# A change to a kernel

A Trainium2 kernel in raw Bass. Each change is traced through the code before it is run; then its result is given, and at the end why.

## The inputs

From the reference program:

~~~python
kernel_name = 'mk_rec_standalone_d1_rec_r8_5995a4'
~~~

The reference program's inputs, by name, type and shape:

~~~text
r_x: int32 [512, 39]
L0_rec_emb: float32 [39000, 16]
L0_rec_sen_w1: float32 [39, 39]
L0_rec_sen_b1: float32 [39]
L0_rec_sen_w2: float32 [39, 39]
L0_rec_sen_b2: float32 [39]
L0_rec_Wb1: float32 [16, 16]
L0_rec_Wb2: float32 [16, 16]
L0_rec_mw0: float32 [400, 23712]
L0_rec_mb0: float32 [400]
L0_rec_g0: float32 [400]
L0_rec_be0: float32 [400]
L0_rec_mw1: float32 [400, 400]
L0_rec_mb1: float32 [400]
L0_rec_g1: float32 [400]
L0_rec_be1: float32 [400]
L0_rec_mw2: float32 [400, 400]
L0_rec_mb2: float32 [400]
L0_rec_g2: float32 [400]
L0_rec_be2: float32 [400]
L0_rec_mw3: float32 [1, 400]
L0_rec_mb3: float32 [1]
~~~

## The kernel

This version passes the check below.

~~~python
import numpy as np
import concourse.bass as bass
from concourse import mybir
from contextlib import ExitStack
BATCH, FIELDS, CHANNELS, ROWS_PER_FIELD = 512, 39, 16, 1000
HIDDEN = 400
EPS = 1e-5
P = 128
BT = BATCH // P
SLOTS = P // CHANNELS
BLOCKS = -(-FIELDS // SLOTS)
LAST = BLOCKS - 1
WIDTH = [min(SLOTS, FIELDS - SLOTS * j) for j in range(BLOCKS)]
ROWS = [CHANNELS * w for w in WIDTH]
PAIRS = FIELDS * (FIELDS - 1) // 2
OC = 4
CH = HIDDEN // OC
PICKED = 10
GATHERED = [len([f for f in range(SLOTS * j, SLOTS * j + WIDTH[j]) if f >= PICKED]) for j in range(BLOCKS)]
X_CHUNKS = [(0, 4), (4, 8), (8, 10)]
TR, TT = 125, 8
PARTS = 3
TMAX = 4
PER_STEP = {1: 4, 2: 2, 3: 1, 4: 1}
def branch_steps():
    steps = [("diag", 0, 0), ("rot", 1, 0), ("rot", 1, 1), ("diag", 1, 0)]
    steps += [("rot", 2, k) for k in range(4)] + [("diag", 2, 0)]
    steps += [("rot", 3, k) for k in range(8)] + [("diag", 3, 0)]
    steps += [("rot", 4, k) for k in range(7)] + [("diag", 4, 0)]
    return steps
def step_tiles(kind, J, k):
    w = WIDTH[J]
    if kind == "rot":
        per = PER_STEP[J]
        return [[(SLOTS * I + a, SLOTS * J + (a + r) % w) for a in range(SLOTS)]
                for r in range(per * k, per * k + per) for I in range(J)]
    tiles = [[tuple(sorted((SLOTS * J + a, SLOTS * J + (a + r) % w))) for a in range(w)] for r in (1, 2, 3)]
    if J in (1, 3):
        tiles.append([(SLOTS * b + a, SLOTS * b + a + 4) for b in (J - 1, J) for a in range(4)])
    return tiles
STEPS = branch_steps()
NSTEP = len(STEPS)
TILES = [len(step_tiles(*s)) for s in STEPS]
STEP_ROWS = [ROWS[J] if kind == "diag" else P for kind, J, _ in STEPS]
NB = 2
def section(kind, J):
    return STEPS.index((kind, J, 0))
BESIDE_PE, BESIDE_ACT, BESIDE_DVE = {}, {}, {}
def beside(plan, after, *work):
    plan.setdefault(after, []).append(work)
def place_block(br, J, turn, lag=1):
    beside(BESIDE_PE, turn, "turn", br, J)
    beside(BESIDE_ACT, turn + lag, "turn", br, J)
    beside(BESIDE_PE, turn + lag, "project", br, J)
    beside(BESIDE_ACT, turn + 2 * lag, "project", br, J)
GATE_AFTER = 16
for pair in range(PICKED // 2):
    if pair == SLOTS // 2:
        beside(BESIDE_PE, -1, "turn", 0, 0)
    beside(BESIDE_PE, -1, "pick", pair)
beside(BESIDE_PE, -1, "project", 0, 0)
beside(BESIDE_ACT, -1, "turn", 0, 0)
beside(BESIDE_ACT, -1, "project", 0, 0)
place_block(0, 1, -1, 0)
place_block(0, 2, 1)
place_block(0, 3, 5)
place_block(0, 4, 11)
beside(BESIDE_DVE, GATE_AFTER - 1, "gate", 0)
for stage in range(4):
    beside(BESIDE_PE, GATE_AFTER + stage, "gate", stage)
    if stage < 3:
        beside(BESIDE_ACT, GATE_AFTER + stage + 1, "gate", stage)
for J in range(BLOCKS):
    beside(BESIDE_DVE, GATE_AFTER + 4 + J, "gate", 3, J)
    place_block(1, J, GATE_AFTER + 5 + J)
def walk(work_beside):
    out, n = [(*w,) for w in work_beside.get(-1, [])], 0
    while n < NB * NSTEP:
        count = 1
        while (n + count) % NSTEP and STEPS[(n + count) % NSTEP][:2] == STEPS[n % NSTEP][:2] \
                and n + count - 1 not in work_beside:
            count += 1
        if count > 2 and count % 2:
            count -= 1
        out.append(("run", n, count))
        n += count
        if n - 1 in work_beside:
            out += work_beside[n - 1]
    return out
def over_run(engine, first, count, body):
    if count <= 2:
        for i in range(count):
            body(i, (first + i) % 2)
        return
    with engine.Fori(0, count, 2) as i:
        for h in range(2):
            body(i + h, (first + h) % 2)
def last_diag(n):
    return max([m for m in range(n) if STEPS[m % NSTEP][0] == "diag"], default=-2)
def operand_dmas(kind, J):
    return 1 if kind == "rot" else 7 + 4 * (J in (1, 3))
def operand_count(n):
    return sum(16 * operand_dmas(*STEPS[m % NSTEP][:2]) for m in range(n + 1) if m % 2 == n % 2)
def build(nc, x_in, xt_in, emb_in, sen_w_in, sen_b_in, wb_in, w0_in, w12_in, w3_in, b3_in, affine_in, y_out):
    fp32, fp32r, i32 = mybir.dt.float32, mybir.dt.float32r, mybir.dt.int32
    bf16, fp16 = mybir.dt.bfloat16, mybir.dt.float16
    ALU = mybir.AluOpType
    ACT = mybir.ActivationFunctionType
    AX = mybir.AxisListType
    scratch = nc.dram_tensor("blocks", (NB, BLOCKS, 3 * P, BATCH), fp32, kind="Internal").ap()
    w0_at, off = [], 0
    for br in range(NB):
        for m in range(NSTEP):
            w0_at.append(off)
            off += STEP_ROWS[m] * TILES[m] * HIDDEN
    ctx = ExitStack()
    with ctx:
        def sb(name, shape, dt=fp32):
            return ctx.enter_context(nc.sbuf_tensor(name, shape, dt))
        def sem(name):
            return ctx.enter_context(nc.semaphore(name))
        index = sb("index", [P, BT, FIELDS], i32)
        field_base = sb("field_base", [P, BT, FIELDS], i32)
        table_row = sb("table_row", [P, BT * FIELDS], i32)
        rows_b = sb("rows_b", [P, BT, FIELDS * CHANNELS])
        ident = sb("ident", [P, P])
        sen_w = sb("sen_w", [FIELDS, 2, FIELDS])
        sen_b = sb("sen_b", [FIELDS, 2])
        wb_diag = sb("wb_diag", [P, NB, P])
        w3 = sb("w3", [CH, OC])
        b3 = sb("b3", [1, 1])
        affine = sb("affine", [CH, 9, OC])
        zmax = sb("zmax", [P, BT * FIELDS])
        gate_t = sb("gate_t", [FIELDS, 3, BATCH])
        emb_t = sb("emb_t", [P, 2, BATCH])
        proj_t = sb("proj_t", [P, NB, BLOCKS, BATCH])
        opA = sb("opA", [P, TMAX, BATCH])
        opB = sb("opB", [P, 2, TMAX, BATCH])
        feat = sb("feat", [P, 2, TMAX, BATCH])
        feat_hi = sb("feat_hi", [P, 2, TMAX, BATCH], fp32r)
        feat_lo = sb("feat_lo", [P, 2, TMAX, BATCH], fp32r)
        w_raw = sb("w_raw", [P, 2, TMAX, HIDDEN])
        w_hi = sb("w_hi", [P, 2, TMAX, HIDDEN], fp32r)
        w_lo = sb("w_lo", [P, 2, TMAX, HIDDEN], fp32r)
        h0_b = opB[:, 0, :, 0:HIDDEN]
        x_all = [a.bitcast(i32) for a in (feat[:, 0, :, :], feat[:, 1, :, :], proj_t[:, 1, 0:2, :])]
        x_half = sb("x_half", [P, PICKED, BATCH], fp16)
        w_raw_flat = w_raw[0:TR, :, :, :].rearrange("p s t o -> p (s t o)")
        table = w_raw_flat[:, 0:PICKED * P]
        rest = w_raw_flat[:, PICKED * P:2 * PICKED * P]
        parts = sb("parts", [TR, PICKED, TT, PARTS, CHANNELS], bf16)
        row_of = sb("row_of", [TR, TT], i32)
        row_ofs = sb("row_ofs", [TR, TT])
        onehot = [sb("onehot", [TR, TT, 2, BATCH], bf16)[:, :, :, :],
                  opB[0:TR, :, :, :].rearrange("p s t b -> p (s t b)").bitcast(bf16).rearrange(
                      "p (t h b) -> p t h b", h=2, b=BATCH)]
        by_field = lambda a: a.rearrange("p (f t e) -> p f t e", f=PICKED, t=TT)
        stats = sb("stats", [CH, OC, 6])
        mean_var = sb("mean_var", [CH, OC, 2])
        norm = sb("norm", [CH, 5, OC])
        eps = sb("eps", [CH, 1])
        unused = sb("unused", [CH, 1])
        y_sb = sb("y_sb", [1, BATCH])
        bank = [ctx.enter_context(nc.psum_tensor(f"bank{i}", [P, 512], fp32)) for i in range(8)]
        acc = bank[0:BT]
        emb_ps, proj_ps, gate_ps0, gate_ps1 = [bank[4], bank[6]], bank[5], bank[6], bank[7]
        index_in = sem("index_in")
        index_made = sem("index_made")
        gathered = [sem(f"gathered{j}") for j in range(BLOCKS)]
        xt_in_sem = [sem(f"xt_in{q}") for q in range(len(X_CHUNKS))]
        table_in = sem("table_in")
        row_of_made = sem("row_of_made")
        row_ofs_ready = sem("row_ofs_ready")
        x_half_ready = sem("x_half_ready")
        part_ready = sem("part_ready")
        rest_ready = sem("rest_ready")
        parts_ready = sem("parts_ready")
        onehot_ready = sem("onehot_ready")
        onehot_used = sem("onehot_used")
        picked = sem("picked")
        const_in = sem("const_in")
        wb_zero = sem("wb_zero")
        ident_made = sem("ident_made")
        eps_made = sem("eps_made")
        acc_done = sem("acc_done")
        embt_ps_ready = sem("embt_ps_ready")
        embt_ready = sem("embt_ready")
        proj_ps_ready = sem("proj_ps_ready")
        proj_ready = sem("proj_ready")
        v_stored = [sem(f"v_stored{j}") for j in range(BLOCKS)]
        p_stored = [sem(f"p_stored{j}") for j in range(BLOCKS)]
        w_in = [sem(f"w_in{s}") for s in range(2)]
        op_in = [sem(f"op_in{s}") for s in range(2)]
        feat_ready = sem("feat_ready")
        feat_hi_ready = sem("feat_hi_ready")
        feat_lo_ready = sem("feat_lo_ready")
        w_hi_ready = sem("w_hi_ready")
        w_lo_ready = sem("w_lo_ready")
        step_done = sem("step_done")
        z_ready = sem("z_ready")
        gate_ps_ready = sem("gate_ps_ready")
        gate_ready = sem("gate_ready")
        gated = sem("gated")
        h0_copied = sem("h0_copied")
        h_ready = sem("h_ready")
        dve_chain = sem("dve_chain")
        var_ready = sem("var_ready")
        root_ready = sem("root_ready")
        norm_ready = sem("norm_ready")
        act_hi_ready = sem("act_hi_ready")
        act_lo_ready = sem("act_lo_ready")
        act_ready = sem("act_ready")
        last_lo_ready = sem("last_lo_ready")
        y_ps_ready = sem("y_ps_ready")
        y_ready = sem("y_ready")
        y_stored = sem("y_stored")
        block = ctx.enter_context(nc.Block())
        @block.sync
        def _(sp):
            sp.dma_start(index[:, :, :], x_in.rearrange("(t p) f -> p t f", p=P)).then_inc(index_in, 16)
            def indices(q):
                a, b = X_CHUNKS[q]
                sp.dma_start(x_all[q][:, 0:b - a, :], xt_in[a:b, :].partition_broadcast(P)).then_inc(xt_in_sem[q], 16)
            indices(0)
            sp.dma_start(table.rearrange("p (f x) -> p f x", f=PICKED),
                         emb_in[0:PICKED * ROWS_PER_FIELD, :].rearrange(
                             "(f p t) e -> p f (t e)", f=PICKED, t=TT)).then_inc(table_in, 16)
            indices(1)
            indices(2)
            sp.wait_ge(wb_zero, 1)
            for br in range(NB):
                for a in range(SLOTS):
                    c = CHANNELS * a
                    sp.dma_start(wb_diag[c:c + CHANNELS, br, c:c + CHANNELS], wb_in[br, :, :]).then_inc(const_in, 16)
            sp.dma_start(sen_w[:, :, :], sen_w_in.rearrange("l k o -> k l o")).then_inc(const_in, 16)
            sp.dma_start(sen_b[:, :], sen_b_in).then_inc(const_in, 16)
            sp.dma_start(w3[:, :], w3_in).then_inc(const_in, 16)
            sp.dma_start(b3[:, :], b3_in).then_inc(const_in, 16)
            sp.dma_start(affine[:, :, :], affine_in).then_inc(const_in, 16)
            def weights(n, first, s, i):
                m = first % NSTEP
                size = STEP_ROWS[m] * TILES[m] * HIDDEN
                src = w0_in[bass.ds(w0_at[first] + i * size, size)].rearrange(
                    "(p x) -> p x", p=STEP_ROWS[m])
                dst = w_raw[0:STEP_ROWS[m], s, 0:TILES[m], :].rearrange("p t o -> p (t o)")
                sp.dma_start(dst, src).then_inc(w_in[s], 16)
            def slices(br, J, row, rows, count, step):
                a = scratch[br, J, bass.ds(row, rows), :]
                return bass.AP(a.tensor, a.offset, [a.ap[0], [step * BATCH, count], a.ap[-1]],
                               runtime_checks=a.runtime_checks)
            def operands(br, kind, J, k, s):
                if kind == "rot":
                    per = PER_STEP[J]
                    sp.dma_start(opB[:, s, 0:per, :], slices(br, J, k * (per * CHANNELS), P, per, CHANNELS)).then_inc(op_in[s], 16)
                    return
                R = ROWS[J]
                sp.dma_start(opB[0:R, s, 0:3, :], slices(br, J, R + CHANNELS, R, 3, CHANNELS)).then_inc(op_in[s], 16)
                for t, r in enumerate((1, 2, 3)):
                    c = CHANNELS * r
                    sp.dma_start(opA[0:R - c, t, :], scratch[br, J, 2 * R:3 * R - c, :]).then_inc(op_in[s], 16)
                    sp.dma_start(opA[R - c:R, t, :], scratch[br, J, R - c:R, :]).then_inc(op_in[s], 16)
                if J in (1, 3):
                    H = P // 2
                    for u, b in enumerate((J - 1, J)):
                        sp.dma_start(opA[H * u:H * u + H, 3, :], scratch[br, b, 2 * P:2 * P + H, :]).then_inc(op_in[s], 16)
                        sp.dma_start(opB[H * u:H * u + H, s, 3, :], scratch[br, b, H:P, :]).then_inc(op_in[s], 16)
            sp.wait_ge(parts_ready, 1)
            for _, n0, count in walk({}):
                br, m0 = divmod(n0, NSTEP)
                kind, J, k0 = STEPS[m0]
                def body(i, s):
                    if n0 >= 2:
                        sp.wait_ge(w_lo_ready, n0 + i - 1)
                    elif not isinstance(i, int) or n0 + i >= 2:
                        sp.wait_ge(w_lo_ready, n0 + i - 1)
                    weights(n0 + i, n0, s, i)
                    if kind == "diag" and last_diag(n0) == n0 - 1:
                        sp.wait_ge(feat_ready, n0)
                    elif n0 >= 2 or (isinstance(i, int) and n0 + i >= 2):
                        sp.wait_ge(feat_ready, n0 + i - 1)
                    sp.wait_ge(v_stored[J], 16 * (br + 1))
                    if kind == "diag":
                        sp.wait_ge(p_stored[J], 16 * (br + 1))
                    operands(br, kind, J, k0 + i, s)
                over_run(sp, n0, count, body)
            for layer in range(2):
                n = NB * NSTEP + layer
                sp.wait_ge(w_lo_ready, n - 1)
                sp.dma_start(w_raw[0:CH, n % 2, :, :], w12_in[:, OC * layer:OC * (layer + 1), :]).then_inc(w_in[n % 2], 16)
            sp.wait_ge(y_ready, 1)
            sp.dma_start(y_out, y_sb[:, :]).then_inc(y_stored, 16)
            sp.wait_ge(y_stored, 16)
        @block.gpsimd
        def _(pool):
            pool.iota(field_base[:, :, :], pattern=[[0, BT], [ROWS_PER_FIELD, FIELDS]], base=0,
                      channel_multiplier=0).then_inc(index_made, 1)
            pool.iota(row_of[:, :], pattern=[[1, TT]], base=0, channel_multiplier=TT).then_inc(row_of_made, 1)
            pool.wait_ge(ident_made, 1)
            pool.affine_select(out=ident[:, :], in_=ident[:, :], compare_op=ALU.not_equal, fill=1.0, base=0,
                               pattern=[[-1, P]], channel_multiplier=1).then_inc(ident_made, 1)
            pool.wait_ge(index_in, 16)
            pool.wait_ge(index_made, 1)
            pool.tensor_tensor(table_row[:, :].rearrange("p (f t) -> p t f", t=BT), index[:, :, :],
                               field_base[:, :, :], ALU.add).then_inc(index_made, 1)
            pool.wait_ge(index_made, 2)
            for j in range(BLOCKS):
                for f in range(max(SLOTS * j, PICKED), SLOTS * j + WIDTH[j]):
                    for t in range(BT):
                        pool.indirect_dma_start(
                            rows_b[:, t, CHANNELS * f:CHANNELS * (f + 1)], None, emb_in,
                            bass.IndirectOffsetOnAxis(ap=table_row[:, BT * f + t:BT * f + t + 1], axis=0),
                        ).then_inc(gathered[j], 16)
            for layer in range(2):
                for c in range(OC - 1):
                    pool.wait_ge(act_ready, OC * layer + c + 1)
                    pool.tensor_tensor(feat_lo[0:CH, layer, c, :], feat[0:CH, layer, c, :],
                                       feat_hi[0:CH, layer, c, :].bitcast(fp32), ALU.subtract).then_inc(act_lo_ready, 1)
                if layer == 0:
                    n = NB * NSTEP + 1
                    pool.wait_ge(w_hi_ready, n + 1)
                    pool.tensor_tensor(w_lo[0:CH, n % 2, :, :], w_raw[0:CH, n % 2, :, :],
                                       w_hi[0:CH, n % 2, :, :].bitcast(fp32), ALU.subtract).then_inc(w_lo_ready, 1)
        @block.scalar
        def _(act):
            def turn(br, J):
                m, R = br * BLOCKS + J, ROWS[J]
                act.wait_ge(embt_ps_ready, m + 1)
                if m >= 2:
                    o = m - 2
                    act.wait_ge(v_stored[o % BLOCKS], 16 * (o // BLOCKS + 1))
                    act.wait_ge(proj_ps_ready, o + 1)
                act.activation(emb_t[0:R, m % 2, :], emb_ps[m % 2][0:R, :], ACT.Copy).then_inc(embt_ready, 1)
                act.wait_ge(embt_ready, m + 1)
                act.dma_start(scratch[br, J, 0:2 * R, :].rearrange("(u r) b -> r u b", u=2),
                              emb_t[0:R, m % 2:m % 2 + 1, :].to_broadcast([R, 2, BATCH])).then_inc(v_stored[J], 16)
            def project(br, J):
                m, R = br * BLOCKS + J, ROWS[J]
                act.wait_ge(proj_ps_ready, m + 1)
                act.activation(proj_t[0:R, br, J, :], proj_ps[0:R, :], ACT.Copy).then_inc(proj_ready, 1)
                act.wait_ge(proj_ready, m + 1)
                act.dma_start(scratch[br, J, 2 * R:3 * R, :], proj_t[0:R, br, J, :]).then_inc(p_stored[J], 16)
            def gate(stage):
                act.wait_ge(gate_ps_ready, stage + 1)
                if stage == 0:
                    act.activation(gate_t[:, 0, :], gate_ps0[0:FIELDS, :], ACT.Copy).then_inc(gate_ready, 1)
                elif stage == 1:
                    act.activation(gate_t[:, 1, :], gate_ps1[0:FIELDS, :], ACT.Relu, bias=sen_b[:, 0:1]).then_inc(gate_ready, 1)
                elif stage == 2:
                    act.activation(gate_t[:, 2, :], gate_ps0[0:FIELDS, :], ACT.Relu, bias=sen_b[:, 1:2]).then_inc(gate_ready, 1)
            act.wait_ge(row_of_made, 1)
            act.activation(row_ofs[:, :], row_of[:, :], ACT.Copy).then_inc(row_ofs_ready, 1)
            def indices(q):
                act.wait_ge(xt_in_sem[q], 16)
                a, b = X_CHUNKS[q]
                act.activation(x_half[:, a:b, :], x_all[q][:, 0:b - a, :], ACT.Copy).then_inc(x_half_ready, 1)
            indices(0)
            act.wait_ge(table_in, 16)
            act.activation(parts[:, :, :, 0, :], by_field(table), ACT.Copy).then_inc(part_ready, 1)
            act.wait_ge(rest_ready, 1)
            act.activation(parts[:, :, :, 1, :], by_field(rest), ACT.Copy).then_inc(part_ready, 1)
            indices(1)
            indices(2)
            act.wait_ge(const_in, 16 * (NB * SLOTS + 5))
            beside_steps = {"turn": turn, "project": project, "gate": gate}
            for what, *args in walk(BESIDE_ACT):
                if what != "run":
                    beside_steps[what](*args)
                else:
                    n0, count = args
                    T, R = TILES[n0 % NSTEP], STEP_ROWS[n0 % NSTEP]
                    def body(i, s):
                        act.wait_ge(w_in[s], w_arrived(n0, i, s))
                        if n0 >= 2 or (isinstance(i, int) and n0 + i >= 2):
                            act.wait_ge(step_done, n0 + i - 1)
                        act.activation(w_hi[0:R, s, 0:T, :], w_raw[0:R, s, 0:T, :], ACT.Copy).then_inc(w_hi_ready, 1)
                        act.wait_ge(feat_ready, n0 + i + 1)
                        act.activation(feat_hi[0:R, s, 0:T, :], feat[0:R, s, 0:T, :], ACT.Copy).then_inc(feat_hi_ready, 1)
                    over_run(act, n0, count, body)
            def hidden_weights(layer):
                n = NB * NSTEP + layer
                act.wait_ge(w_in[n % 2], 16 * (n // 2 + 1))
                act.activation(w_hi[0:CH, n % 2, :, :], w_raw[0:CH, n % 2, :, :], ACT.Copy).then_inc(w_hi_ready, 1)
            act.wait_ge(step_done, NB * NSTEP - 1)
            hidden_weights(0)
            act.wait_ge(eps_made, 1)
            act.activation(unused[:, :], eps[:, :], ACT.Sqrt)
            for t in range(BT):
                act.wait_ge(acc_done, t + 1)
                act.activation(h0_b[:, t, :], acc[t][:, 0:HIDDEN], ACT.Copy).then_inc(h0_copied, 1)
            for layer in range(3):
                src = bank[4:8] if layer % 2 == 0 else bank[0:4]
                def root(c):
                    act.wait_ge(var_ready, OC * layer + c + 1)
                    if layer >= 1:
                        act.wait_ge(norm_ready, OC * (layer - 1) + c + 1)
                    act.activation(norm[:, 0, c:c + 1], mean_var[:, c, 1:2], ACT.Sqrt, bias=eps[:, :]).then_inc(root_ready, 1)
                root(0)
                for c in range(OC):
                    act.wait_ge(norm_ready, OC * layer + c + 1)
                    if layer < 2:
                        act.activation(feat_hi[0:CH, layer, c, :], src[c][0:CH, :], ACT.Relu,
                                       bias=norm[:, 4, c:c + 1], scale=norm[:, 1, c:c + 1]).then_inc(act_hi_ready, 1)
                        if c + 1 < OC:
                            root(c + 1)
                    act.activation(feat[0:CH, layer % 2, c, :], src[c][0:CH, :], ACT.Relu,
                                   bias=norm[:, 4, c:c + 1], scale=norm[:, 1, c:c + 1]).then_inc(act_ready, 1)
                    if layer == 2 and c + 1 < OC:
                        root(c + 1)
                if layer == 0:
                    hidden_weights(1)
            act.wait_ge(y_ps_ready, 1)
            act.activation(y_sb[:, :], bank[0][0:1, :], ACT.Identity, bias=b3[:, 0:1]).then_inc(y_ready, 1)
        @block.vector
        def _(dve):
            dve.memset(wb_diag[:, :, :], 0.0).then_inc(wb_zero, 1)
            dve.memset(ident[:, :], 0.0).then_inc(ident_made, 1)
            dve.memset(eps[:, :], EPS).then_inc(eps_made, 1)
            def compare(pair):
                if pair >= 2:
                    dve.wait_ge(onehot_used, pair - 1)
                for t in range(TT):
                    last = dve.tensor_scalar(onehot[pair % 2][:, t, :, :], x_half[0:TR, 2 * pair:2 * pair + 2, :],
                                             row_ofs[:, t:t + 1], None, ALU.is_equal)
                last.then_inc(onehot_ready, 1)
            def collect(first, count, pairs):
                dve.wait_ge(onehot_used, pairs)
                for t in range(BT):
                    dve.tensor_reduce(
                        rows_b[:, t, CHANNELS * first:CHANNELS * (first + count)].rearrange("p (f e) -> p f e", e=CHANNELS),
                        acc[t][:, PARTS * CHANNELS * first:PARTS * CHANNELS * (first + count)].rearrange(
                            "p (f q e) -> p f e q", q=PARTS, e=CHANNELS),
                        AX.X, ALU.add).then_inc(picked, 1)
            dve.wait_ge(row_ofs_ready, 1)
            dve.wait_ge(x_half_ready, 1)
            compare(0)
            dve.wait_ge(part_ready, 1)
            dve.tensor_tensor(by_field(rest), by_field(table), parts[:, :, :, 0, :], ALU.subtract).then_inc(rest_ready, 1)
            dve.wait_ge(part_ready, 2)
            dve.tensor_tensor(parts[:, :, :, 2, :], by_field(rest), parts[:, :, :, 1, :], ALU.subtract).then_inc(parts_ready, 1)
            compare(1)
            dve.wait_ge(x_half_ready, 2)
            compare(2)
            compare(3)
            dve.wait_ge(x_half_ready, 3)
            compare(4)
            collect(0, SLOTS, SLOTS // 2)
            collect(SLOTS, PICKED - SLOTS, PICKED // 2)
            def gate(stage, j=None):
                if stage == 0:
                    for j in range(1, BLOCKS):
                        dve.wait_ge(gathered[j], 16 * BT * GATHERED[j])
                    dve.tensor_reduce(zmax[:, :], rows_b[:, :, :].rearrange("p t (f e) -> p (t f) e", e=CHANNELS),
                                      AX.X, ALU.max).then_inc(z_ready, 1)
                if stage == 3:
                    dve.wait_ge(gate_ps_ready, 4)
                    dve.wait_ge(embt_ps_ready, BLOCKS)
                    w = WIDTH[j]
                    rows = rows_b[:, :, P * j:P * j + ROWS[j]].rearrange("p t (f e) -> p t f e", e=CHANNELS)
                    a = gate_ps1[:, 0:BT * FIELDS].rearrange("p (t f) -> p t f", t=BT)
                    a = a[:, :, SLOTS * j:SLOTS * j + w].unsqueeze(3).to_broadcast([P, BT, w, CHANNELS])
                    dve.tensor_tensor(rows, rows, a, ALU.mult).then_inc(gated, 1)
            def product(br, kind, J, n, s, T, R):
                dst = feat[0:R, s, 0:T, :]
                if kind == "diag":
                    a, b = opA[0:R, 0:T, :], opB[0:R, s, 0:T, :]
                elif J == 1:
                    a = proj_t[:, br, 0:1, :].to_broadcast([P, T, BATCH])
                    b = opB[:, s, 0:T, :]
                elif J == 2:
                    dst = dst.rearrange("p (r i) b -> p r i b", i=2)
                    a = proj_t[:, br, 0:2, :].unsqueeze(1).to_broadcast([P, 2, 2, BATCH])
                    b = opB[:, s, 0:2, :].unsqueeze(2).to_broadcast([P, 2, 2, BATCH])
                else:
                    a = proj_t[:, br, 0:J, :]
                    b = opB[:, s, 0:1, :].to_broadcast([P, T, BATCH])
                dve.tensor_tensor(dst, a, b, ALU.mult).then_inc(feat_ready, 1)
            for what, *args in walk(BESIDE_DVE):
                if what != "run":
                    gate(*args)
                    continue
                n0, count = args
                br, m0 = divmod(n0, NSTEP)
                kind, J, _ = STEPS[m0]
                T, R = TILES[m0], STEP_ROWS[m0]
                if kind == "rot":
                    dve.wait_ge(proj_ready, br * BLOCKS + J)
                def body(i, s):
                    def low_weights():
                        dve.wait_ge(w_hi_ready, n0 + i + 1)
                        dve.tensor_tensor(w_lo[0:R, s, 0:T, :], w_raw[0:R, s, 0:T, :],
                                          w_hi[0:R, s, 0:T, :].bitcast(fp32), ALU.subtract).then_inc(w_lo_ready, 1)
                    if n0 == 0:
                        low_weights()
                    dve.wait_ge(op_in[s], op_arrived(n0, i, s))
                    product(br, kind, J, n0 + i, s, T, R)
                    if n0 > 0:
                        low_weights()
                    dve.wait_ge(feat_hi_ready, n0 + i + 1)
                    dve.tensor_tensor(feat_lo[0:R, s, 0:T, :], feat[0:R, s, 0:T, :],
                                      feat_hi[0:R, s, 0:T, :].bitcast(fp32), ALU.subtract).then_inc(feat_lo_ready, 1)
                over_run(dve, n0, count, body)
            chain = [0]
            def link(ins):
                chain[0] += 1
                ins.then_inc(dve_chain, 1)
                dve.wait_ge(dve_chain, chain[0])
            dve.wait_ge(const_in, 16 * (NB * SLOTS + 5))
            n = NB * NSTEP
            dve.wait_ge(w_hi_ready, n + 1)
            dve.tensor_tensor(w_lo[0:CH, n % 2, :, :], w_raw[0:CH, n % 2, :, :],
                              w_hi[0:CH, n % 2, :, :].bitcast(fp32), ALU.subtract).then_inc(w_lo_ready, 1)
            for layer in range(3):
                src = bank[4:8] if layer % 2 == 0 else bank[0:4]
                def statistics(c):
                    dve.wait_ge(h_ready, OC * layer + c + 1)
                    link(dve.bn_stats(stats[:, c, :], src[c][0:CH, :]))
                    if layer >= 1:
                        dve.wait_ge(root_ready, OC * (layer - 1) + c + 1)
                    dve.bn_aggr(mean_var[:, c, :], stats[:, c, :]).then_inc(var_ready, 1)
                def scale_and_shift(c):
                    col = lambda q: norm[:, q, c:c + 1]
                    bias, gain, beta = (affine[:, 3 * layer + q, c:c + 1] for q in range(3))
                    dve.wait_ge(var_ready, OC * layer + c + 1)
                    if layer >= 1:
                        dve.wait_ge(act_ready, OC * (layer - 1) + c + 1)
                    link(dve.tensor_tensor(col(2), mean_var[:, c, 0:1], bias, ALU.add))
                    dve.tensor_tensor(col(3), bias, col(2), ALU.subtract).then_inc(dve_chain, 1)
                    chain[0] += 1
                    dve.wait_ge(root_ready, OC * layer + c + 1)
                    link(dve.reciprocal(col(0), col(0)))
                    link(dve.tensor_tensor(col(1), gain, col(0), ALU.mult))
                    dve.scalar_tensor_tensor(out=col(4), in0=col(3), scalar=col(1), in1=beta, op0=ALU.mult,
                                             op1=ALU.add).then_inc(norm_ready, 1)
                for c in range(OC):
                    statistics(c)
                    scale_and_shift(c)
                if layer < 2:
                    dve.wait_ge(act_ready, OC * (layer + 1))
                    dve.tensor_tensor(feat_lo[0:CH, layer, OC - 1, :], feat[0:CH, layer, OC - 1, :],
                                      feat_hi[0:CH, layer, OC - 1, :].bitcast(fp32), ALU.subtract).then_inc(last_lo_ready, 1)
        @block.tensor
        def _(pe):
            def turn(br, J):
                m, R = br * BLOCKS + J, ROWS[J]
                if br == 0 and SLOTS * J < PICKED:
                    pe.wait_ge(picked, BT * (J + 1))
                if br == 0 and GATHERED[J]:
                    pe.wait_ge(gathered[J], 16 * BT * GATHERED[J])
                if br == 1:
                    pe.wait_ge(gated, J + 1)
                if m >= 2:
                    pe.wait_ge(embt_ready, m - 1)
                for t in range(BT):
                    last = pe.transpose(emb_ps[m % 2][0:R, t * P:(t + 1) * P],
                                        rows_b[:, t, P * J:P * J + R], ident[:, :])
                last.then_inc(embt_ps_ready, 1)
            def project(br, J):
                m, R = br * BLOCKS + J, ROWS[J]
                pe.wait_ge(embt_ready, m + 1)
                if m >= 1:
                    pe.wait_ge(proj_ready, m)
                if m == 0:
                    pe.wait_ge(const_in, 16 * (NB * SLOTS + 5))
                pe.matmul(proj_ps[0:R, :], wb_diag[0:R, br, 0:R], emb_t[0:R, m % 2, :],
                          start=True, stop=True).then_inc(proj_ps_ready, 1)
            def gate(stage):
                if stage == 0:
                    pe.wait_ge(z_ready, 1)
                    for t in range(BT):
                        last = pe.transpose(gate_ps0[0:FIELDS, t * P:(t + 1) * P],
                                            zmax[:, t * FIELDS:(t + 1) * FIELDS], ident[:, :])
                elif stage < 3:
                    pe.wait_ge(gate_ready, stage)
                    dst = (gate_ps0, gate_ps1)[stage % 2]
                    last = pe.matmul(dst[0:FIELDS, :], sen_w[:, stage - 1, :], gate_t[:, stage - 1, :],
                                     start=True, stop=True)
                else:
                    pe.wait_ge(gate_ready, 3)
                    for t in range(BT):
                        last = pe.transpose(gate_ps1[:, t * FIELDS:(t + 1) * FIELDS],
                                            gate_t[:, 2, t * P:(t + 1) * P], ident[0:FIELDS, 0:FIELDS])
                last.then_inc(gate_ps_ready, 1)
            def pick(pair):
                if pair == 0:
                    pe.wait_ge(parts_ready, 1)
                pe.wait_ge(onehot_ready, pair + 1)
                for h in range(2):
                    f = 2 * pair + h
                    for b in range(BT):
                        for t in range(TT):
                            last = pe.matmul(acc[b][:, f * PARTS * CHANNELS:(f + 1) * PARTS * CHANNELS],
                                             onehot[pair % 2][:, t, h, b * P:(b + 1) * P],
                                             parts[:, f, t, :, :].rearrange("p q e -> p (q e)"),
                                             start=(t == 0), stop=(t == TT - 1))
                last.then_inc(onehot_used, 1)
            pe.wait_ge(ident_made, 2)
            beside_steps = {"turn": turn, "project": project, "gate": gate, "pick": pick}
            for what, *args in walk(BESIDE_PE):
                if what != "run":
                    beside_steps[what](*args)
                else:
                    n0, count = args
                    T, R = TILES[n0 % NSTEP], STEP_ROWS[n0 % NSTEP]
                    if n0 == NB * NSTEP - 1:
                        break
                    def body(i, s):
                        pe.wait_ge(w_lo_ready, n0 + i + 1)
                        pe.wait_ge(feat_lo_ready, n0 + i + 1)
                        for q in range(T):
                            for t in range(BT):
                                hi = feat_hi[0:R, s, q, t * P:(t + 1) * P]
                                lo = feat_lo[0:R, s, q, t * P:(t + 1) * P]
                                out = acc[t][:, 0:HIDDEN]
                                first = n0 == 0 and q == 0
                                pe.matmul(out, hi, w_hi[0:R, s, q, :], start=first, stop=False)
                                pe.matmul(out, hi, w_lo[0:R, s, q, :], start=False, stop=False)
                                last = pe.matmul(out, lo, w_hi[0:R, s, q, :], start=False, stop=False)
                        last.then_inc(step_done, 1)
                    over_run(pe, n0, count, body)
            def turn_sums(t):
                pe.wait_ge(h0_copied, t + 1)
                for c in range(OC):
                    last = pe.transpose(bank[4 + c][0:CH, t * P:(t + 1) * P], h0_b[:, t, c * CH:(c + 1) * CH], ident[:, :])
                    if t == BT - 1:
                        last.then_inc(h_ready, 1)
            n = NB * NSTEP - 1
            T, R, s = TILES[n % NSTEP], STEP_ROWS[n % NSTEP], n % 2
            pe.wait_ge(w_lo_ready, n + 1)
            pe.wait_ge(feat_lo_ready, n + 1)
            for t in range(BT):
                for q in range(T):
                    hi = feat_hi[0:R, s, q, t * P:(t + 1) * P]
                    lo = feat_lo[0:R, s, q, t * P:(t + 1) * P]
                    out = acc[t][:, 0:HIDDEN]
                    pe.matmul(out, hi, w_hi[0:R, s, q, :], start=False, stop=False)
                    pe.matmul(out, hi, w_lo[0:R, s, q, :], start=False, stop=False)
                    last = pe.matmul(out, lo, w_hi[0:R, s, q, :], start=False, stop=q == T - 1)
                last.then_inc(acc_done, 1)
                if t >= 1:
                    turn_sums(t - 1)
            turn_sums(BT - 1)
            for layer in range(2):
                dst = bank[0:4] if layer % 2 == 0 else bank[4:8]
                def product(k, c, weights, inputs, start=False, stop=False):
                    return pe.matmul(dst[c][0:CH, :], weights[0:CH, layer, k, c * CH:(c + 1) * CH],
                                     inputs[0:CH, layer, k, :], start=start, stop=stop)
                pe.wait_ge(w_lo_ready, NB * NSTEP + layer + 1)
                for k in range(OC // 2):
                    pe.wait_ge(act_hi_ready, OC * layer + k + 1)
                    for c in range(OC):
                        product(k, c, w_hi, feat_hi, start=(k == 0))
                        product(k, c, w_lo, feat_hi)
                for k in range(OC // 2):
                    pe.wait_ge(act_lo_ready, (OC - 1) * layer + k + 1)
                    for c in range(OC):
                        product(k, c, w_hi, feat_lo)
                for c in range(OC):
                    for k in range(OC // 2, OC):
                        if c == 0:
                            pe.wait_ge(act_hi_ready, OC * layer + k + 1)
                        product(k, c, w_hi, feat_hi)
                        product(k, c, w_lo, feat_hi)
                    for k in range(OC // 2, OC):
                        if c == 0 and k < OC - 1:
                            pe.wait_ge(act_lo_ready, (OC - 1) * layer + k + 1)
                        elif c == 0:
                            pe.wait_ge(last_lo_ready, layer + 1)
                        last = product(k, c, w_hi, feat_lo, stop=(k == OC - 1))
                    last.then_inc(h_ready, 1)
            for k in range(OC):
                pe.wait_ge(act_ready, 2 * OC + k + 1)
                last = pe.matmul(bank[0][0:1, :], w3[:, k:k + 1], feat[0:CH, 0, k, :],
                                 start=(k == 0), stop=(k == OC - 1))
            last.then_inc(y_ps_ready, 1)
def w_arrived(n0, i, s):
    if isinstance(i, int):
        return 16 * ((n0 + i) // 2 + 1)
    h = (s - n0) % 2
    return 16 * ((n0 + h) // 2 + 1) + 8 * (i - h)
def op_arrived(n0, i, s):
    if isinstance(i, int):
        return operand_count(n0 + i)
    h = (s - n0) % 2
    kind, J, _ = STEPS[n0 % NSTEP]
    return operand_count(n0 + h) + 8 * operand_dmas(kind, J) * (i - h)
def pair_column(i, j):
    return i * (2 * FIELDS - i - 1) // 2 + (j - i - 1)
def weight_layout():
    out = []
    for br in range(NB):
        for s in STEPS:
            cols = np.array([[br * PAIRS + pair_column(i, j) for i, j in tile] for tile in step_tiles(*s)])
            cols = cols[:, :, None] * CHANNELS + np.arange(CHANNELS)
            out.append(cols.reshape(len(cols), -1).T)
    return out
def kernel(**inputs):
    import concourse.bacc as bacc
    from concourse.bass_utils import run_bass_kernel_spmd
    get = lambda name: np.asarray(inputs["L0_rec_" + name])
    w0t = get("mw0").T
    arrays = {
        "x": np.asarray(inputs["r_x"]),
        "xt": np.asarray(inputs["r_x"]).T[0:PICKED * SLOTS],
        "emb": get("emb"),
        "sen_w": np.stack([get("sen_w1").T, get("sen_w2").T]),
        "sen_b": np.stack([get("sen_b1"), get("sen_b2")], axis=1),
        "wb": np.stack([get("Wb1").T, get("Wb2").T]),
        "w0": np.concatenate([w0t[cols].reshape(-1) for cols in weight_layout()]),
        "w12": np.concatenate([get(n).T.reshape(OC, CH, HIDDEN).transpose(1, 0, 2) for n in ("mw1", "mw2")], axis=1),
        "w3": get("mw3").reshape(OC, CH).T,
        "b3": get("mb3").reshape(1, 1),
        "affine": np.stack([get(f"{n}{l}").reshape(OC, CH).T for l in range(3) for n in ("mb", "g", "be")], axis=1),
    }
    arrays = {f"in_{k}": np.ascontiguousarray(v) for k, v in arrays.items()}
    nc = bacc.Bacc("TRN2", target_bir_lowering=False, num_devices=1)
    args = [nc.dram_tensor(k, v.shape, mybir.dt.from_np(v.dtype), kind="ExternalInput").ap() for k, v in arrays.items()]
    y = nc.dram_tensor("out_y", (1, BATCH), mybir.dt.float32, kind="ExternalOutput").ap()
    build(nc, *args, y)
    r = run_bass_kernel_spmd(nc, [arrays], core_ids=[0])
    return r.results[0]["out_y"].reshape(BATCH, 1)
~~~

## The check

Each version is built for the chip and then run in the instruction-level simulator with its race detector on. The run must end, and the outputs must be finite and agree with the reference within bounds. A version can fail by a data race, a semaphore race, a deadlock, NaN or inf, wrong values, a read of memory that it has not written, or a refusal by the build. The simulator fills memory that was never written with NaN and refuses most reads of bytes that still belong to an earlier tile. The race detector takes semaphore waits and drains, with what follows from them, as order. Queue order serves between TensorE's matmuls and transposes, except in the row-tile case below; on another engine it does not order a compute instruction's write after an earlier compute instruction's read, whatever the distance. It also counts as data races, when nothing orders them, two engines on one PSUM bank and 32-partition quadrant, reads included; two matmuls from different row tiles of one tiling mode into one bank and quadrant; and two Pool instructions in which different Q7 cores both read or both write the same 16 partitions, the cores being counted from each operand's start partition. A wait on an engine's compute instruction covers its earlier compute instructions. Most reads of SBUF or PSUM bytes last written under another tensor's name are refused, padding included.

## Change 1, to the kernel above

~~~diff
--- before.py
+++ after.py
@@ -100,7 +100,7 @@
 def operand_dmas(kind, J):
     return 1 if kind == "rot" else 7 + 4 * (J in (1, 3))
 def operand_count(n):
-    return sum(16 * operand_dmas(*STEPS[m % NSTEP][:2]) for m in range(n + 1) if m % 2 == n % 2)
+    return sum(16 * (3 if m == 0 else operand_dmas(*STEPS[m % NSTEP][:2])) for m in range(n + 1) if m % 2 == n % 2)
 def build(nc, x_in, xt_in, emb_in, sen_w_in, sen_b_in, wb_in, w0_in, w12_in, w3_in, b3_in, affine_in, y_out):
     fp32, fp32r, i32 = mybir.dt.float32, mybir.dt.float32r, mybir.dt.int32
     bf16, fp16 = mybir.dt.bfloat16, mybir.dt.float16
@@ -191,6 +191,10 @@
         p_stored = [sem(f"p_stored{j}") for j in range(BLOCKS)]
         w_in = [sem(f"w_in{s}") for s in range(2)]
         op_in = [sem(f"op_in{s}") for s in range(2)]
+        first_in = [sem(f"first_in{t}") for t in range(TILES[0] - 1)]
+        first_feat_ready = sem("first_feat_ready")
+        first_hi_ready = sem("first_hi_ready")
+        first_lo_ready = sem("first_lo_ready")
         feat_ready = sem("feat_ready")
         feat_hi_ready = sem("feat_hi_ready")
         feat_lo_ready = sem("feat_lo_ready")
@@ -248,6 +252,10 @@
                 a = scratch[br, J, bass.ds(row, rows), :]
                 return bass.AP(a.tensor, a.offset, [a.ap[0], [step * BATCH, count], a.ap[-1]],
                                runtime_checks=a.runtime_checks)
+            def first_operands(br, J, t, r, signal):
+                R, c = ROWS[J], CHANNELS * r
+                sp.dma_start(opA[0:R - c, t, :], scratch[br, J, 2 * R:3 * R - c, :]).then_inc(signal, 16)
+                sp.dma_start(opA[R - c:R, t, :], scratch[br, J, R - c:R, :]).then_inc(signal, 16)
             def operands(br, kind, J, k, s):
                 if kind == "rot":
                     per = PER_STEP[J]
@@ -256,24 +264,30 @@
                 R = ROWS[J]
                 sp.dma_start(opB[0:R, s, 0:3, :], slices(br, J, R + CHANNELS, R, 3, CHANNELS)).then_inc(op_in[s], 16)
                 for t, r in enumerate((1, 2, 3)):
-                    c = CHANNELS * r
-                    sp.dma_start(opA[0:R - c, t, :], scratch[br, J, 2 * R:3 * R - c, :]).then_inc(op_in[s], 16)
-                    sp.dma_start(opA[R - c:R, t, :], scratch[br, J, R - c:R, :]).then_inc(op_in[s], 16)
+                    first_operands(br, J, t, r, op_in[s])
                 if J in (1, 3):
                     H = P // 2
                     for u, b in enumerate((J - 1, J)):
                         sp.dma_start(opA[H * u:H * u + H, 3, :], scratch[br, b, 2 * P:2 * P + H, :]).then_inc(op_in[s], 16)
                         sp.dma_start(opB[H * u:H * u + H, s, 3, :], scratch[br, b, H:P, :]).then_inc(op_in[s], 16)
             sp.wait_ge(parts_ready, 1)
+            weights(0, 0, 0, 0)
+            weights(1, 1, 1, 0)
+            sp.wait_ge(v_stored[0], 16)
+            sp.wait_ge(p_stored[0], 16)
+            for t in range(TILES[0]):
+                signal = first_in[t] if t < TILES[0] - 1 else op_in[0]
+                sp.dma_start(opB[:, 0, t, :], scratch[0, 0, P + CHANNELS * (t + 1):2 * P + CHANNELS * (t + 1), :]).then_inc(signal, 16)
+                first_operands(0, 0, t, t + 1, signal)
             for _, n0, count in walk({}):
+                if n0 == 0:
+                    continue
                 br, m0 = divmod(n0, NSTEP)
                 kind, J, k0 = STEPS[m0]
                 def body(i, s):
-                    if n0 >= 2:
+                    if not (isinstance(i, int) and n0 + i == 1):
                         sp.wait_ge(w_lo_ready, n0 + i - 1)
-                    elif not isinstance(i, int) or n0 + i >= 2:
-                        sp.wait_ge(w_lo_ready, n0 + i - 1)
-                    weights(n0 + i, n0, s, i)
+                        weights(n0 + i, n0, s, i)
                     if kind == "diag" and last_diag(n0) == n0 - 1:
                         sp.wait_ge(feat_ready, n0)
                     elif n0 >= 2 or (isinstance(i, int) and n0 + i >= 2):
@@ -362,6 +376,14 @@
             indices(2)
             act.wait_ge(const_in, 16 * (NB * SLOTS + 5))
             beside_steps = {"turn": turn, "project": project, "gate": gate}
+            def first_step():
+                act.wait_ge(w_in[0], 16)
+                act.activation(w_hi[:, 0, 0:TILES[0], :], w_raw[:, 0, 0:TILES[0], :], ACT.Copy).then_inc(w_hi_ready, 1)
+                for t in range(TILES[0]):
+                    last = t == TILES[0] - 1
+                    act.wait_ge(*((feat_ready, 1) if last else (first_feat_ready, t + 1)))
+                    act.activation(feat_hi[:, 0, t, :], feat[:, 0, t, :], ACT.Copy).then_inc(
+                        feat_hi_ready if last else first_hi_ready, 1)
             for what, *args in walk(BESIDE_ACT):
                 if what != "run":
                     beside_steps[what](*args)
@@ -369,6 +391,9 @@
                     n0, count = args
                     T, R = TILES[n0 % NSTEP], STEP_ROWS[n0 % NSTEP]
                     def body(i, s):
+                        if n0 == 0:
+                            first_step()
+                            return
                         act.wait_ge(w_in[s], w_arrived(n0, i, s))
                         if n0 >= 2 or (isinstance(i, int) and n0 + i >= 2):
                             act.wait_ge(step_done, n0 + i - 1)
@@ -474,6 +499,21 @@
                     a = proj_t[:, br, 0:J, :]
                     b = opB[:, s, 0:1, :].to_broadcast([P, T, BATCH])
                 dve.tensor_tensor(dst, a, b, ALU.mult).then_inc(feat_ready, 1)
+            def first_step():
+                dve.wait_ge(w_hi_ready, 1)
+                dve.tensor_tensor(w_lo[:, 0, 0:TILES[0], :], w_raw[:, 0, 0:TILES[0], :],
+                                  w_hi[:, 0, 0:TILES[0], :].bitcast(fp32), ALU.subtract).then_inc(w_lo_ready, 1)
+                for t in range(TILES[0] + 1):
+                    last = t == TILES[0] - 1
+                    if t < TILES[0]:
+                        dve.wait_ge(*((op_in[0], operand_count(0)) if last else (first_in[t], 16 * 3)))
+                        dve.tensor_tensor(feat[:, 0, t, :], opA[:, t, :], opB[:, 0, t, :], ALU.mult).then_inc(
+                            feat_ready if last else first_feat_ready, 1)
+                    if t >= 1:
+                        u, last = t - 1, t == TILES[0]
+                        dve.wait_ge(*((feat_hi_ready, 1) if last else (first_hi_ready, u + 1)))
+                        dve.tensor_tensor(feat_lo[:, 0, u, :], feat[:, 0, u, :], feat_hi[:, 0, u, :].bitcast(fp32),
+                                          ALU.subtract).then_inc(feat_lo_ready if last else first_lo_ready, 1)
             for what, *args in walk(BESIDE_DVE):
                 if what != "run":
                     gate(*args)
@@ -490,11 +530,11 @@
                         dve.tensor_tensor(w_lo[0:R, s, 0:T, :], w_raw[0:R, s, 0:T, :],
                                           w_hi[0:R, s, 0:T, :].bitcast(fp32), ALU.subtract).then_inc(w_lo_ready, 1)
                     if n0 == 0:
-                        low_weights()
+                        first_step()
+                        return
                     dve.wait_ge(op_in[s], op_arrived(n0, i, s))
                     product(br, kind, J, n0 + i, s, T, R)
-                    if n0 > 0:
-                        low_weights()
+                    low_weights()
                     dve.wait_ge(feat_hi_ready, n0 + i + 1)
                     dve.tensor_tensor(feat_lo[0:R, s, 0:T, :], feat[0:R, s, 0:T, :],
                                       feat_hi[0:R, s, 0:T, :].bitcast(fp32), ALU.subtract).then_inc(feat_lo_ready, 1)
@@ -605,8 +645,11 @@
                         break
                     def body(i, s):
                         pe.wait_ge(w_lo_ready, n0 + i + 1)
-                        pe.wait_ge(feat_lo_ready, n0 + i + 1)
+                        if n0 > 0:
+                            pe.wait_ge(feat_lo_ready, n0 + i + 1)
                         for q in range(T):
+                            if n0 == 0:
+                                pe.wait_ge(*((feat_lo_ready, 1) if q == T - 1 else (first_lo_ready, q + 1)))
                             for t in range(BT):
                                 hi = feat_hi[0:R, s, q, t * P:(t + 1) * P]
                                 lo = feat_lo[0:R, s, q, t * P:(t + 1) * P]
~~~

### Trace

1. Hunks, in the diff's order.
- `operand_count`: step 0 counts 3 DMAs instead of 7; feeds the `op_in` thresholds.
- Semaphores: `first_in[0..1]`, `first_feat_ready`, `first_hi_ready`, `first_lo_ready`.
- SP: `first_operands` factored out; weights for steps 0 and 1 and the operands of step 0 issued before the loop, with opB split per tile; the loop skips `n0 == 0`, and step 1 skips its `weights` call.
- ACT: `first_step`, one `w_hi` copy and three `feat_hi` copies in slot 0.
- DVE: `first_step`, with `w_lo`, three products and three `feat_lo` subtractions interleaved; `low_weights()` unconditional afterwards.
- PE: step 0 waits per tile q.

2. Run shapes. STEPS[0] is ("diag",0,0) and STEPS[1], STEPS[2] are ("rot",1,·). Every `walk` therefore emits ("run",0,1), so `body(0,0)` runs once with `n0 == 0`. In SP's `walk({})` the next run is (1,2) with integer i. TILES[0] = 3 (J=0 adds no fourth tile), STEP_ROWS[0] = 128, NSTEP = 4+5+9+8 = 26. Two `first_in` semaphores match `TILES[0] - 1`. Using `[:, ...]` for `[0:R, ...]` is the same range.

3. Are the DMA contents of step 0 the same? The old opB source was `slices(br, J, R + CHANNELS, R, 3, CHANNELS)`: tile t takes rows 144+16t to 272+16t. The new source `P + CHANNELS*(t+1) : 2*P + CHANNELS*(t+1)` gives 144..272, 160..288, 176..304, identical and below 384. These rows pass 2R = 256 into the projection, so `p_stored[0]` is needed as well as `v_stored[0]`; both are waited for at 16 first. The opA halves with r = t+1 are c = 16, 32, 48 as before. Together they fill all 128 partitions.

4. Does the opB write meet onehot[1], which aliases both slots of opB on partitions 0 to 124? Picks 1 and 3 read it. PE's turn(0,0) is placed after pick 3. ACT's store of v follows `embt_ps_ready` 1, whose PE instruction covers those picks, and SP waits for `v_stored[0]`. Pair 4 uses onehot[0], its own buffer. DVE's compare(3) precedes pick 3 through `onehot_ready`. Closed.

5. Does the early `weights(1, 1, 1, 0)` overwrite table or rest? Slot 1 starts at element 1600 of w_raw's row and rest spans 1280 to 2560, so it overlaps rest. SP first waits for `parts_ready` 1. That DVE instruction is the last reader of rest and itself follows `part_ready` 2, ACT's last read of it. Table's readers are earlier in the same chain. With first = 1, i = 0 the source offset is w0_at[1] and size uses TILES[1] = 4, as the old call had. Step 1 then skips its call, so w_in[1] gets 16 once, and `w_arrived(1,0,1)` = 16.

6. Weight slot reuse. Step 2 (n0=1, i=1) is not the exempted case: it waits for `w_lo_ready` 1, then loads slot 0. DVE's w_lo of step 0 waited for `w_hi_ready` 1, which follows ACT's `w_in[0]` ≥ 16. So both readers are done and the second increment of w_in[0] cannot help the first wait. Step 3 waits for `w_lo_ready` 2 before touching w_in[1]. In the loops i is an expression, and the new condition keeps the wait for `n0+i-1`.

7. Operand counts. Step 0 gives first_in[0] 48, first_in[1] 48 and op_in[0] 48. `operand_count(0)` = 48. Step 2 is a rot: 64, matching 48 plus one DMA. m = 26, the second branch's diag 0, is not 0 and still goes through `operands`: 1 + 3·2 = 7 DMAs, counted 7. Odd sums never include m = 0. The loop form adds 16·dmas per two steps from a base `operand_count(n0+h)`, with no loop starting at 0. All consistent to the last step.

8. Can step 2's op_in[0] increment satisfy the wait for 48? SP waits for `feat_ready` 1 before operands of step 2. Now only the third product raises feat_ready, and DVE waited for op_in[0] ≥ 48 before it. That product also covers the two earlier ones, so opB slot 0 is free. opA is next written at step 3, after `feat_ready` 2. Closed.

9. Interleave by hand. DVE: w_lo; t=0 product (first_feat 1); t=1 product (first_feat 2), wait first_hi 1, lo 0; t=2 wait op_in 48, product (feat_ready 1), wait first_hi 2, lo 1; t=3 wait feat_hi_ready 1, lo 2 (feat_lo_ready 1). ACT: w_hi; first_feat 1 → hi 0; first_feat 2 → hi 1; feat_ready 1 → hi 2. Each ACT copy needs only a product that DVE issues before waiting on that copy, so there is no cycle. SP issues everything needed without waiting for step 0's compute. Each of the new counters is raised by a single engine in order; no foreign increment can meet a wait.

10. DVE reads of its own output. The Trainium skill's VectorE page says the DRAIN does not make same-engine read-after-write safe. Lo u reads feat u only after ACT's hi u, which itself waited for the product of u. The ordering passes through that semaphore pair. w_raw reaches DVE through ACT's w_hi in the same manner.

11. First overwrites of old data. feat slot 0 aliases x_all[0]; DVE waited for `x_half_ready` 3 before compare(4), so ACT has finished reading it. The next write of feat slot 0 is step 2's product; is it ordered after lo 2 of step 0 on DVE? ACT's feat_hi of step 1 waits for `feat_ready` 2, a DVE instruction later than lo 2, and DVE waits for `feat_hi_ready` 2 before step 2. That closes the write-after-read. ACT's read of feat at hi 2 is covered by `feat_hi_ready` 1.

12. PE. q=0 waits for first_lo 1, q=1 for 2, q=2 for feat_lo_ready 1; `w_lo_ready` 1 covers w_lo and, through it, w_hi. Each lo follows its hi, so feat_hi is ordered too. ACT writing hi q+1 while PE reads q touches other bytes. `first` is still true only for q = 0 on each of banks 0 to 3, and the sum order is unchanged. collect's reads of those banks are behind `picked` 8, awaited by turn(0,1), which stands before run 0. Later writes of slot 0's hi and w_hi wait for step_done 1, incremented after q = 2; DVE's w_lo and feat_lo at step 2 follow ACT's w_hi and feat_hi.

13. Legality. New DVE operands are SBUF tensors starting at partition 0, so the two-quadrant hang condition does not arise. ACT writes fp32r as before. No SBUF growth. Five semaphores on about 75 stay under the 256 on the core, of which some are reserved.

14. Weighing. No count, order or content differs harmfully. The riskiest new access is the early write of opB slot 0 and of feat tile by tile; it is closed by `sp.wait_ge(v_stored[0], 16)` behind pick 3, and by feat_ready being raised only on the last tile. The forecast is a pass.

Verdict before the run: it passes the check (chance of passing: 94 in 100).

### Result

The version passed the check.

## Why change 1 passed

A near version produced NaN or inf:

~~~text
NonfiniteError: blocks has 8192 nan elements, 12.5%
~~~

From that version to this one:

~~~diff
--- before.py
+++ after.py
@@ -275,9 +275,8 @@
             weights(1, 1, 1, 0)
             sp.wait_ge(v_stored[0], 16)
+            sp.wait_ge(p_stored[0], 16)
             for t in range(TILES[0]):
                 signal = first_in[t] if t < TILES[0] - 1 else op_in[0]
                 sp.dma_start(opB[:, 0, t, :], scratch[0, 0, P + CHANNELS * (t + 1):2 * P + CHANNELS * (t + 1), :]).then_inc(signal, 16)
-                if t == 0:
-                    sp.wait_ge(p_stored[0], 16)
                 first_operands(0, 0, t, t + 1, signal)
             for _, n0, count in walk({}):
~~~

The likeliest place to break was step 0's opB load, now issued per tile. Tile t reads block rows `P + CHANNELS * (t + 1)` to `2*P + CHANNELS * (t + 1)`: 144 to 272 for t = 0. `turn` stores only rows 0 to 255 (`0:2 * R`, R = 128). Rows 256 to 383 come from `project`, whose store raises `p_stored[0]`. Every opB tile therefore reads projection rows, the first included. `sp.wait_ge(p_stored[0], 16)` before the loop keeps all of them behind that store.

The near version waited only for `v_stored[0]` before tile 0's opB DMA and took the `p_stored[0]` wait after it, under `if t == 0`. That DMA could read rows 256 to 271 before `project` had stored them. The message fits exactly: 16 rows of 512 are 8192 elements, and 8192 of 128 × 512 = 65536 is 12.5%, in the tensor named `blocks`. It names no instruction pair, but in these lines only the t = 0 opB load precedes the wait.

The deciding rule is that a DMA's data has landed only at its full semaphore count, so a dependent DMA that nothing else orders behind it must wait for that count. It comes from the Trainium skill's DMA page; the NaN fill of unwritten memory comes from the check.

On a chip. No chip run of this version is shown, and a pass in the simulator leaves that open.

The trace in hindsight. Step 3 decided it: "These rows pass 2R = 256 into the projection, so `p_stored[0]` is needed as well as `v_stored[0]`". The near version's message confirms that need.

Step 13 is false in "Five semaphores on about 75": the kernel before the change declares 66, so the total is 71, still under the 256 on the core, of which some are reserved.

Step 9 is false in "Each of the new counters is raised by a single engine in order": each `first_in[t]` is raised by three DMAs whose increments may land in any order. What holds there is the full count of 48, which no other DMA can help to reach.

Step 14 names `sp.wait_ge(v_stored[0], 16)` for the early write of opB slot 0; that line closes the overwrite, while the read side of the same DMA rests on the `p_stored[0]` wait of step 3.

The pass agrees with the counts of step 7 and the interleave of step 9 in the simulator. No step rested on left-out lines.

To carry over. When a combined load is split or moved ahead of its old waits, work out the source rows of each piece, the first included, and check that each piece stands behind the completion count of every store that writes those rows.
